# A change to a kernel

A Trainium2 kernel in raw Bass. Each change is traced through the code before it is run; then its result is given, and at the end why.

## The inputs

From the reference program:

~~~python
kernel_name = 'mk_lm_tower_d1_tok_ids1024_r4_413bc0'
~~~

The reference program's inputs, by name, type and shape:

~~~text
x: int32 [8, 512]
L0_tok_embed_table: float32 [500, 256]
L0_tok_conv_w: float32 [256, 1, 31]
L0_tok_conv_b: float32 [256]
L0_attn_w_qkv: float32 [256, 3072]
L0_attn_w_out: float32 [1024, 256]
L0_attn_b_out: float32 [256]
L0_ffn_router_w: float32 [8, 256]
L0_ffn_w1: float32 [256, 3072]
L0_ffn_w2: float32 [3072, 256]
~~~

## The kernel

This version passes the check below. Parts that the changes do not touch are left out, as marked.

~~~python
from contextlib import ExitStack
from dataclasses import dataclass
from typing import Callable
import concourse.bass as bass
from concourse import mybir
F32 = mybir.dt.float32
F32R = mybir.dt.float32r
BF16 = mybir.dt.bfloat16
I32 = mybir.dt.int32
U32 = mybir.dt.uint32
ALU = mybir.AluOpType
ACT = mybir.ActivationFunctionType
AX = mybir.AxisListType.X
P = 128
BATCHES, SEQ, DIM = 8, 512, 256
TOKENS = BATCHES * SEQ
TAPS = 31
PAD = TAPS // 2
HEADS, DH = 16, 64
INNER = HEADS * DH
SCALE = DH ** -0.5
EPS = 1e-5
BLK = 32
CG = P // BLK
NBLK = SEQ // BLK
GROUPS = DIM // CG
SETS = GROUPS // 4
WIN = 2 * BLK
PITCH = 64
KC = DIM // P
TT = SEQ // P
PAIRS = INNER // P
# ... lines 33 to 39 stand in the diff
WIDTHS = [NARROW_W] * 4 + [MAXW] * 4
NARROW = sum(w == NARROW_W for w in WIDTHS)
WIDE = EXPERTS - NARROW
FC = MAXW // P
TOPK = 2
QROWS = TOKENS + P
FILLER_ROW = EXPERTS * QROWS
ROW = DIM + 2
TILES = TOKENS * TOPK // P + EXPERTS - 1
AHEAD = 2
SLOTS = 8
TABLE = -(-TILES // SLOTS) * SLOTS
FILLERS = TABLE - TOKENS * TOPK // P
TURN = 2
RING = 4
TOTAL_W = sum(WIDTHS)
@dataclass
class Programs:
    sync: Callable
    gpsimd: Callable
    scalar: Callable
    vector: Callable
    tensor: Callable
    queued: object = None
    stored: object = None
class Batch:
    def __init__(self, n, par, half):
        self.n, self.par, self.half = n, par, half
    def nth(self, per, k):
        return self.n * per + k
    def is_first(self, count):
        return self.n < count
class Dispatch:
    def __init__(self, sbuf, sem):
        self.filler = sbuf("filler", [P, ROW])
        self.filler_at = sbuf("filler_at", [P, FILLERS, 2], I32)
        self.count = sbuf("count", [P, EXPERTS])
        self.count_i = sbuf("count_i", [P, EXPERTS], I32)
        self.tiles = sbuf("tiles", [P, EXPERTS])
        self.upto = sbuf("upto", [P, EXPERTS, EXPERTS])
# ... lines 80 to 85 left out
        self.consts, self.filler_ready, self.ends_ready, self.filled, self.chain, self.ready = (sem(n) for n in (
            "table_consts", "filler_ready", "ends_ready", "filled", "table_chain", "table_ready"))
def wait_apart(engine, sem, value, passed):
    engine.wait_ge(sem, value)
    engine.sem_inc(passed, 1)
def unless_none(fn):
    def part(b, *args):
        if b is not None:
            fn(b, *args)
    return part
def head_at(a, r):
    return 4 * (a // 2) + 2 * r + a % 2
def on_all(vector):
    return vector.partition_broadcast(P)
def tower(nc, x, embeddings, conv_w, conv_b, w_qkv, w_out, b_out, router_w, w1, w2, out):
    top = ExitStack()
    with top:
        bank = [top.enter_context(nc.psum_tensor(f"bank{i}", [P, 512], F32)) for i in range(8)]
        def sem(name):
            return top.enter_context(nc.semaphore(name))
        def sbuf(stack, name, shape, dt=F32):
            return stack.enter_context(nc.sbuf_tensor(name, shape, dt))
        taps_d = nc.dram_tensor("taps_d", [DIM + 1, PITCH], F32).ap()
        h_d = nc.dram_tensor("h_d", [TOKENS, DIM], F32).ap()
        queue_d = nc.dram_tensor("queue_d", [FILLER_ROW + FILLERS * P, ROW], F32).ap()
        ident = sbuf(top, "ident", [P, P])
        base = sbuf(top, "base", [P, EXPERTS])
        base0 = sbuf(top, "base0", [P, EXPERTS])
        store = sbuf(top, "store", [P, 3, TOTAL_W])
        table = Dispatch(lambda *args: sbuf(top, *args), sem)
        w1_first = sbuf(top, "w1_first", [P, 2, EXPERTS * MAXW], F32R)
        wqk_hi, wqk_lo = (w1_first[:, n].rearrange("p (k n) -> p k n", k=KC) for n in range(2))
        with ExitStack() as early:
            second_half = sbuf(early, "second_half", [P, 2 * EXPERTS * MAXW])[:]
        w1_second = sbuf(top, "w1_second", [P, 2, EXPERTS * MAXW], F32R)
        w1_parts = (w1_first, w1_second)
        w1_hi_ready, w1_lo_ready, w1_zero = (sem(n) for n in ("w1_hi_ready", "w1_lo_ready", "w1_zero"))
        h_stored = sem("h_stored")
        loaded = [sem(f"loaded{i}") for i in range(2)]
        raw_in = [sem(f"raw_in{n}") for n in range(4)]
        with ExitStack() as attn_ctx:
            wv_t = sbuf(attn_ctx, "wv_t", [P, PAIRS, DIM])
            wo = sbuf(attn_ctx, "wo", [P, PAIRS, DIM])
            bo_all = sbuf(attn_ctx, "bo_all", [P, DIM])
            h_in = sbuf(attn_ctx, "h_in", [P, 2, TT, DIM])
# ... lines 131 to 137 stand in the diff
                       w1_parts, w1_hi_ready, w1_lo_ready, w1_zero)
        with ExitStack() as ctx:
            expert_work = experts(nc, ctx, sem, bank, ident, store, raw_in, table, queue_d, out, w1_parts, w1_lo_ready,
                                  w1_zero, attending.queued, attending.stored)
            with nc.Block() as block:
                @block.sync
                def _(sp):
                    attending.sync(sp)
                    expert_work.sync(sp)
                @block.gpsimd
                def _(pool):
                    attending.gpsimd(pool)
                    expert_work.gpsimd(pool)
                @block.scalar
                def _(act):
                    attending.scalar(act)
                    expert_work.scalar(act)
                @block.vector
                def _(dve):
                    attending.vector(dve)
                    expert_work.vector(dve)
                @block.tensor
                def _(pe):
# ... lines 161 to 167 stand in the diff
    rows = second_half.rearrange("p (i c) -> p i c", c=DIM)
    turned = sbuf("turned", [P, 4, 4, NBLK + 1, BATCHES])
    taps = sbuf("taps", [P, KC, TAPS])
    padded = sbuf("padded", [P, KC, PITCH])
    zeros = sbuf("zeros", [1, PITCH])
    windows = sbuf("windows", [P, GROUPS, WIN])
    banded = sbuf("banded", [P, 2, 16, CG, WIN])
    same_ch = sbuf("same_ch", [P, CG])
    head_rows = sbuf("head_rows", [P, 1])
    tail_rows = sbuf("tail_rows", [P, 1])
    cb_all = sbuf("cb_all", [P, DIM])
    rw = sbuf("rw", [EXPERTS, DIM])
# ... lines 180 to 192 stand in the diff
    taps_out, gathered, zeros_ready = (sem(n) for n in ("taps_out", "gathered", "zeros_ready"))
    windows_in = [sem(f"windows_in{q}") for q in range(4)]
    padded_zero, padded_ready, ident_zero, ident_ready, masks_ready = (sem(n) for n in (
        "padded_zero", "padded_ready", "ident_zero", "ident_ready", "masks_ready"))
    rows_turned, turned_ready, banded_ready, conv_done, conv_added = (sem(n) for n in (
        "rows_turned", "turned_ready", "banded_ready", "conv_done", "conv_added"))
    wqk_hi_ready, wqk_lo_ready, wv_turned, wv_copied = (sem(n) for n in (
        "wqk_hi_ready", "wqk_lo_ready", "wv_turned", "wv_copied"))
    def load_windows(eng, q):
        width = 16 * PITCH
# ... lines 203 to 208 stand in the diff
            parts.append((src[:, INNER:].rearrange("p (j r x d) -> p r j x d", r=2, x=2, d=DH)[:, r],
                          dst[:, INNER:].rearrange("p (j x r d) -> p r j x d", r=2, x=2, d=DH)[:, r]))
        return parts
    with nc.Block() as block:
        @block.sync
        def _(sp):
            sp.dma_start(ids[:], x).then_inc(ids_in, 16)
            sp.dma_start(taps[:], conv_w.rearrange("(p a) o k -> p a (o k)", a=KC)).then_inc(taps_in, 16)
            sp.wait_ge(zeros_ready, 1)
            sp.dma_start(taps_d[DIM:DIM + 1, :], zeros[:]).then_inc(taps_out, 16)
            sp.wait_ge(padded_ready, 1)
            sp.dma_start(taps_d[0:DIM, :].rearrange("(p a) j -> p a j", a=KC), padded[:]).then_inc(taps_out, 16)
            sp.wait_ge(taps_out, 32)
            load_windows(sp, 0)
            load_windows(sp, 1)
            sp.dma_start(wv, w_qkv.rearrange("(k p) n -> p k n", p=P)[:, :, 2 * INNER:3 * INNER]
                         ).then_inc(wv_in, 16)
# ... lines 226 to 231 stand in the diff
                    sp.dma_start(wo[DH * r:DH * r + DH, c::2],
                                 w_out.rearrange("(j r c e) n -> r c e j n", r=2, c=2, e=DH)[r, c]
                                 ).then_inc(wo_in, 16)
            sp.dma_start(bo_all[:], on_all(b_out)).then_inc(wo_in, 16)
            sp.wait_ge(wo_in, 80)
            sp.wait_ge(conv_added, SETS)
            for b in range(2):
                sp.dma_start(h_in[:, b], stored_h(store, b).rearrange("s (i t c) -> s i t c", t=TT, c=DIM)
                             ).then_inc(loaded[b], 16)
        @block.gpsimd
        def _(pool):
            nc.gpsimd.memset(ident[:], 0.0).then_inc(ident_zero, 1)
            pool.wait_ge(ident_zero, 1)
            nc.gpsimd.affine_select(out=ident[:], in_=ident[:], compare_op=ALU.not_equal, fill=1.0, base=0,
                                    pattern=[[-1, P]], channel_multiplier=1).then_inc(ident_ready, 1)
            nc.gpsimd.iota(word_no[:], [[P, VC]], base=0, channel_multiplier=1,
                           allow_small_or_imprecise_dtypes=True).then_inc(word_no_ready, 1)
            pool.wait_ge(ids_in, 16)
            for i in range(GATHERED):
                pool.indirect_dma_start(out=rows[:, BLK - 1 - i, :], out_offset=None, in_=embeddings,
                                        in_offset=bass.IndirectOffsetOnAxis(ap=ids[:, i:i + 1].bitcast(U32), axis=0)
                                        ).then_inc(gathered, 16)
            for k in range(KC):
                pool.wait_ge(wqk_hi_ready, k + 1)
                for (src, high), (_, low) in zip(by_rows(wqk[:, k], wqk_hi[:, k]), by_rows(wqk[:, k], wqk_lo[:, k])):
                    last = nc.gpsimd.tensor_tensor(low, src, high.bitcast(F32), ALU.subtract)
# ... lines 258 to 282 stand in the diff
                    last = nc.scalar.activation(high, src, ACT.Copy)
                last.then_inc(wqk_hi_ready, 1)
            make_banded(2)
            make_banded(3)
        @block.vector
        def _(dve):
            nc.vector.memset(words[:, VC - 1], 0.0).then_inc(words_zero, 1)
            nc.vector.memset(padded[:], 0.0).then_inc(padded_zero, 1)
            nc.vector.memset(zeros[:], 0.0).then_inc(zeros_ready, 1)
            dve.wait_ge(padded_zero, 1)
            dve.wait_ge(taps_in, 16)
            nc.vector.tensor_copy(padded[:, :, PITCH - TAPS:PITCH], taps[:, :, ::-1]).then_inc(padded_ready, 1)
            dve.wait_ge(ident_ready, 1)
            nc.vector.tensor_reduce(same_ch[:], ident[:].rearrange("p (i c) -> p c i", c=CG), AX, ALU.add
                                    ).then_inc(masks_ready, 1)
            nc.vector.tensor_reduce(tail_rows[:], ident[:, P - CG * PAD:P], AX, ALU.add).then_inc(masks_ready, 1)
            nc.vector.tensor_reduce(head_rows[:], ident[:, 0:P - CG * PAD], AX, ALU.add).then_inc(masks_ready, 1)
# ... lines 300 to 315 stand in the diff
                dst = turned[:, s % 4]
                nc.vector.tensor_copy(dst[:, :, 1:NBLK], src[:, :, 1:NBLK])
                nc.vector.tensor_scalar(dst[:, :, 0], src[:, :, 0], head_rows[:, 0:1], None, ALU.mult)
                nc.vector.tensor_scalar(dst[:, :, NBLK], src[:, :, 0], tail_rows[:, 0:1], None, ALU.mult
                                        ).then_inc(turned_ready, 1)
            def add_bias(s):
                dve.wait_ge(conv_done, s + 1)
                if s == 0:
                    dve.wait_ge(bias_in, 16)
                src = bank[4 + s % 4][:].rearrange("p (g c o) -> p g c o", g=4, c=CG)
                dst = h[:].rearrange("p o (c g) -> p g c o", c=CG)[:, 4 * s:4 * s + 4]
                bias = cb_all[:].rearrange("p (c g) -> p g c", c=CG)[:, 4 * s:4 * s + 4].unsqueeze(3
                    ).to_broadcast([P, 4, CG, BLK])
                nc.vector.tensor_tensor(dst, src, bias, ALU.add).then_inc(conv_added, 1)
            dve.wait_ge(ids_in, 16)
# ... lines 331 to 340 stand in the diff
                                      bank[n][:].rearrange("p (a k) -> p a k", a=2)).then_inc(wv_copied, 1)
# ... lines 342 to 348 stand in the diff
            for s in range(SETS):
                if s + 2 < SETS:
                    take_turned(s + 2)
                add_bias(s)
        @block.tensor
        def _(pe):
            def turn(s):
                if s >= 4:
                    pe.wait_ge(turned_ready, s - 3)
                else:
                    pe.wait_ge(wv_copied, s + 1)
                for g in range(4):
                    last = nc.tensor.transpose(bank[s % 4][:, P * g:P * g + P],
                                               rows.rearrange("p i (c g) -> p g (i c)", c=CG)[:, 4 * s + g],
                                               ident[:])
                last.then_inc(rows_turned, 1)
# ... lines 365 to 371 stand in the diff
                for g in range(4):
                    o = bank[4 + s % 4][:, P * g:P * g + P]
                    cols = turned[:, s % 4, g].rearrange("p s b -> p (s b)")
                    m = banded[:, (s // 4) % 2, 4 * (s % 4) + g]
                    nc.tensor.matmul(o, cols[:, 0:P], m[:, :, BLK:WIN], start=True, stop=False)
                    last = nc.tensor.matmul(o, cols[:, BATCHES:BATCHES + P], m[:, :, 0:BLK],
# ... lines 378 to 405 stand in the diff
                    for k in range(KC):
                        last = nc.tensor.transpose(bank[n][:, 256 * a + P * k:256 * a + P * k + P],
# ... lines 408 to 418 stand in the diff
            for s in range(SETS):
                if s + 2 < SETS:
                    turn(s + 2)
                conv(s)
def raw_piece(weights, n):
    w1, w2 = weights
    if n < KC:
        return w1.rearrange("(k p) n -> k p n", p=P)[n]
    return w2.rearrange("(h c p) n -> h p c n", p=P, h=2)[n - KC]
def raw_place(store, n):
    return store[:, n % 3] if n < KC else store[:, n % 3].rearrange("p (c n) -> p c n", n=DIM)
def stored_h(store, b):
    return store[b::BATCHES].rearrange("p a n -> p (a n)")[:, 0:BLK * DIM]
def store_h(sp, h_d, store, b):
    return sp.dma_start(h_d.rearrange("(b s o) c -> s b (o c)", b=BATCHES, o=BLK)[:, b], stored_h(store, b))
def piece(store, n, dst):
    r = store[:, n % 3]
    if n < KC:
        own = NARROW * NARROW_W
        return [(r[:, 0:own].rearrange("p (e w) -> p e w", w=NARROW_W),
                 dst[:, WIDE * MAXW:].rearrange("p (e w) -> p e w", w=MAXW)[:, :, 0:NARROW_W]),
                (r[:, own:], dst[:, 0:WIDE * MAXW])]
    r = r.rearrange("p (c n) -> p c n", n=DIM)
    if n == KC:
        return [(r[:, 0:8].rearrange("p (e c) n -> p e (c n)", c=2),
                 dst[:, WIDE * FC:].rearrange("p (e c) n -> p e (c n)", c=FC)[:, :, 0:2 * DIM]),
                (r[:, 8:12], dst[:, 0:4])]
    return [(r, dst[:, 4:WIDE * FC])]
def attend(nc, ctx, sem, bank, ident, base, base0, rw_t, w1, w2, h_d, store, h_in, loaded, h_stored, raw_in,
           table, queue_d, out, second_half, wqk_hi, wqk_lo, wv_t, wo, bo_all,
           w1_parts, w1_hi_ready, w1_lo_ready, w1_zero):
    def sbuf(name, shape, dt=F32):
        return ctx.enter_context(nc.sbuf_tensor(name, shape, dt))
    res = sbuf("res", [P, 2, TT, DIM])
    xn = sbuf("xn", [P, TT, DIM])
    xt_hi = sbuf("xt_hi", [P, 2, KC, SEQ], F32R)
    xt_lo = sbuf("xt_lo", [P, 2, KC, SEQ], F32R)
    q = second_half.rearrange("p (b t n) -> p b t n", b=2, t=TT)
    q_max = sbuf("q_max", [P, 2, 8])
    q_sum = sbuf("q_sum", [P, 2, 8])
# ... lines 459 to 491 left out
    before = sbuf("before", [P, P], BF16)
# ... lines 493 to 495 left out
    stored = [sem(f"stored{i}") for i in range(2)]
    consts_pool = sem("consts_pool")
    ln_chain, stats_ready, var_ready, rstd_ready, xn_ready = (
        sem(n) for n in ("ln_chain", "stats_ready", "var_ready", "rstd_ready", "xn_ready"))
    res_ready, qk_psum, xt_hi_ready, xt_lo_ready, q_chain = (
        sem(n) for n in ("res_ready", "qk_psum", "xt_hi_ready", "xt_lo_ready", "q_chain"))
    q_shifted, q_exp_ready, q_inv_ready, q_ready, k_max_ready = (
        sem(n) for n in ("q_shifted", "q_exp_ready", "q_inv_ready", "q_ready", "k_max_ready"))
    k_exp_ready, k_psum, k_ready, tail_chain, tail_psum = (
        sem(n) for n in ("k_exp_ready", "k_psum", "k_ready", "tail_chain", "tail_psum"))
    ctx_ready, g_ready, m_hi_ready, m_lo_ready, res_added = (
        sem(n) for n in ("ctx_ready", "g_ready", "m_hi_ready", "m_lo_ready", "res_added"))
    stats2_ready, var2_ready, rstd2_ready, row_ready, x2t_ready = (
        sem(n) for n in ("stats2_ready", "var2_ready", "rstd2_ready", "row_ready", "x2t_ready"))
    prob_exp_ready, counted_ready, rank_psum, slots_ready, queued = (
        sem(n) for n in ("prob_exp_ready", "counted_ready", "rank_psum", "slots_ready", "queued"))
    route_chain, logits_psum, logits_ready, dve_passed, pool_passed, pe_passed = (
        sem(n) for n in ("route_chain", "logits_psum", "logits_ready", "dve_passed", "pool_passed", "pe_passed"))
    QK_USES, Q_UNITS, TAIL_USES = 2 + 2 * TT + PAIRS, 2 * TT, 12
    LN_LINKS, Q_LINKS, TAIL_LINKS, BEST_LINKS, ROUTE_LINKS = 1, 2 * Q_UNITS, 2, 6, 15
    def qk_bank(use):
        return bank[use % 3]
    def k_bank(c):
        return bank[3 + c % 2]
    def tail_bank(use):
        return bank[5 + use % 3]
    def steps(engine, step):
        batches = [Batch(n, n % 2, n // 2) for n in range(BATCHES)]
        def at(n):
            return batches[n] if 0 <= n < BATCHES else None
        for n in range(-1, BATCHES + 2):
            step(at(n), at(n - 1), at(n + 1), at(n - 2))
    def sync(sp):
        @unless_none
        def load(b):
            if b.is_first(2):
                if b.n == 1:
                    for later in range(2, BATCHES):
                        store_h(sp, h_d, store, later).then_inc(h_stored, 16)
# ... lines 535 to 537 left out
            if b.is_first(3):
                sp.wait_ge(h_stored, 16 * (BATCHES - 2))
                for par in range(2):
                    sp.wait_ge(loaded[par], 16)
            sp.dma_start(h_in[:, b.par], h_d[b.n * SEQ:b.n * SEQ + SEQ, :].rearrange("(p t) c -> p t c", t=TT)
                         ).then_inc(loaded[b.par], 16)
            if b.is_first(3) and b.n == 2:
                for n in range(3):
                    sp.dma_start(raw_place(store, n), raw_piece((w1, w2), n)).then_inc(raw_in[n], 16)
                sp.wait_ge(table.filler_ready, 3)
                sp.dma_start(out[TOKENS:TOKENS + P, :], table.filler[:, 0:DIM]).then_inc(table.filled, 16)
                sp.dma_start(queue_d[FILLER_ROW:, :].rearrange("(k p) n -> p k n", p=P),
                             table.filler[:].unsqueeze(1).to_broadcast([P, FILLERS, ROW])).then_inc(table.filled, 16)
# ... lines 551 to 563 left out
        sp.dma_start(raw_place(store, 3), raw_piece((w1, w2), 3)).then_inc(raw_in[3], 16)
        sp.wait_ge(table.ends_ready, 1)
        for e in range(EXPERTS):
            at = sp.value_load(table.end_i[0:1, e:e + 1], min_val=0, max_val=FILLER_ROW)
            sp.dma_start(queue_d[bass.ds(at, P), :], table.filler[:]).then_inc(table.filled, 16)
    def gpsimd(pool):
# ... lines 570 to 583 left out
        nc.gpsimd.memset(table.upto[:], 1.0).then_inc(table.consts, 1)
# ... lines 585 to 587 left out
        nc.gpsimd.affine_select(out=table.upto[:], in_=table.upto[:], compare_op=ALU.is_ge, fill=0.0, base=0,
# ... lines 589 to 599 left out
        def residual(b):
            pool.wait_ge(loaded[b.par], (b.half + 1) * 16)
# ... lines 602 to 606 left out
            nc.gpsimd.tensor_tensor(res[:, b.par], h_in[:, b.par],
                                    bo_all[:].unsqueeze(1).to_broadcast([P, TT, DIM]), ALU.add
# ... lines 609 to 621 left out
        def q_norm(b, u):
            pool.wait_ge(q_inv_ready, b.nth(Q_UNITS, u + 1))
            v = q[:, b.par, u // 2, 512 * (u % 2):512 * (u % 2) + 512].rearrange("p (h d) -> p h d", d=DH)
            nc.gpsimd.tensor_tensor(v, v, q_inv[:, b.par, u].unsqueeze(2).to_broadcast([P, 8, DH]), ALU.mult
# ... lines 626 to 636 left out
        def w1_pads(last):
            pool.wait_ge(qk_psum, BATCHES * QK_USES)
            pool.wait_ge(tail_psum, last.nth(TAIL_USES, 2))
            for kk in range(KC):
                for part in range(2):
                    pad = w1_parts[kk][:, part].bitcast(F32)[:, WIDE * MAXW:]
# ... lines 643 to 660 left out
    def scalar(act):
        def copy(dst, src, waits, done):
            for s, v in waits:
                act.wait_ge(s, v)
            nc.scalar.activation(dst, src, ACT.Copy).then_inc(done, 1)
# ... lines 666 to 704 left out
        def w1_high(last, kk):
# ... lines 706 to 708 left out
            for src, dst in piece(store, kk, w1_parts[kk][:, 0]):
                done = nc.scalar.activation(dst, src, ACT.Copy)
# ... lines 711 to 751 left out
    def vector(dve):
# ... lines 753 to 760 left out
        def ln_stats(b):
            dve.wait_ge(loaded[b.par], (b.half + 1) * 16)
            for t in range(TT):
                last = nc.vector.bn_stats(stats[:, t], h_in[:, b.par, t])
# ... lines 765 to 769 left out
        def ln_apply(b):
# ... lines 771 to 773 left out
            for t in range(TT):
                last = nc.vector.tensor_scalar(xn[:, t], h_in[:, b.par, t], mean_var[:, t, 0:1], rstd[:, t:t + 1],
                                               ALU.subtract, ALU.mult)
            last.then_inc(xn_ready, 1)
        @unless_none
        def xt_low(b, kk):
            dve.wait_ge(xt_hi_ready, b.nth(KC, kk + 1))
            nc.vector.tensor_tensor(xt_lo[:, b.par, kk], qk_bank(kk)[:], xt_hi[:, b.par, kk].bitcast(F32),
                                    ALU.subtract).then_inc(xt_lo_ready, 1)
        @unless_none
        def q_shift(b, u):
# ... lines 785 to 789 left out
            nc.vector.tensor_tensor(v, src, q_max[:, u % 2].unsqueeze(2).to_broadcast([P, 8, DH]), ALU.subtract
# ... lines 791 to 806 left out
        def context_take(b, n):
# ... lines 808 to 811 left out
            nc.vector.tensor_tensor(context[:, 4 * n:4 * n + 4],
                                    tail_bank(n)[:, 0:4 * DH].rearrange("p (a d) -> p a d", a=4),
                                    k_inv[:, 4 * n:4 * n + 4].unsqueeze(2).to_broadcast([P, 4, DH]), ALU.mult
                                    ).then_inc(ctx_ready, 1)
        @unless_none
        def m_low(b):
            dve.wait_ge(m_hi_ready, b.nth(1, 1))
            nc.vector.tensor_tensor(m_lo[:], tail_bank(6)[:].rearrange("p (a n) -> p a n", a=2),
                                    m_hi[:].bitcast(F32), ALU.subtract).then_inc(m_lo_ready, 1)
# ... lines 821 to 838 left out
        def ln2_apply(b):
# ... lines 840 to 842 left out
            for t in range(TT):
                last = nc.vector.tensor_scalar(row[:, t, :, 0:DIM],
                                               res[:, b.par, t].unsqueeze(1).to_broadcast([P, TOPK, DIM]),
                                               mean_var2[:, t, 0:1], rstd2[:, t:t + 1], ALU.subtract, ALU.mult)
            last.then_inc(row_ready, 1)
        @unless_none
        def route_best(b):
# ... lines 850 to 863 left out
            full = [P, TOPK * TT, EXPERTS]
            then(nc.vector.tensor_tensor(
                which[:], expert_no[:].unsqueeze(1).to_broadcast(full),
                best_atf[:].rearrange("p c t -> p (c t)").unsqueeze(2).to_broadcast(full), ALU.is_equal))
# ... lines 868 to 871 left out
        def route_slots(b):
# ... lines 873 to 878 left out
            then(nc.vector.tensor_tensor(place[:], rank[:, 0:TT], base[:].unsqueeze(1).to_broadcast(
# ... lines 880 to 884 left out
            nc.vector.tensor_tensor(row[:, :, :, DIM], best[:, :, 0:TOPK],
                                    top_sum[:].unsqueeze(2).to_broadcast([P, TT, TOPK]), ALU.mult)
            then(nc.vector.tensor_copy(row[:].bitcast(I32)[:, :, :, DIM + 1],
                                       token_no[:].unsqueeze(2).to_broadcast([P, TT, TOPK])))
# ... lines 889 to 897 left out
        def w1_low(last, kk):
            dve.wait_ge(w1_hi_ready, kk + 1)
            hi, lo = (piece(store, kk, w1_parts[kk][:, part]) for part in range(2))
            for (src, high), (_, dst) in zip(hi, lo):
                done = nc.vector.tensor_tensor(dst, src, high.bitcast(F32), ALU.subtract)
# ... lines 903 to 950 left out
        space, at = x2_t[:].rearrange("p k n -> p (k n)"), [0]
        def taken(rows, n):
            at[0] += n
            return space[0:rows, at[0] - n:at[0]]
# ... lines 955 to 959 left out
        chained(nc.vector.tensor_tensor(table.count[:], base[:], base0[:], ALU.subtract))
# ... lines 961 to 967 left out
        chained(nc.vector.tensor_tensor(upto_tiles, table.upto[:], table.tiles[:].unsqueeze(1).to_broadcast(
            [P, EXPERTS, EXPERTS]), ALU.mult))
        chained(nc.vector.tensor_reduce(table.end[:], upto_tiles, AX, ALU.add))
        full = [1, TABLE, EXPERTS]
        chained(nc.vector.tensor_tensor(passed, table.end[0:1].unsqueeze(1).to_broadcast(full),
                                     table.tile_no[:].unsqueeze(2).to_broadcast(full), ALU.is_le))
        chained(nc.vector.tensor_reduce(expert_f, passed, AX, ALU.add))
        chained(nc.vector.tensor_tensor(passed, passed, table.tiles[0:1].unsqueeze(1).to_broadcast(full),
                                        ALU.mult))
        chained(nc.vector.tensor_reduce(start_f, passed, AX, ALU.add))
        chained(nc.vector.tensor_tensor(start_f, table.tile_no[:], start_f, ALU.subtract))
# ... lines 979 to 995 left out
    def tensor(pe):
        pe.wait_ge(consts_pool, 9)
        def first(b):
            return b.is_first(1)
        def qk_free(b, use):
            prev = use - 3
            if prev < 0:
                if first(b):
# ... lines 1004 to 1015 left out
        def tail_free(b, use):
            prev = use - 3
            if prev < 0 and first(b):
# ... lines 1019 to 1022 left out
        def xt(b, kk):
            pe.wait_ge(xn_ready, b.nth(1, 1))
            qk_free(b, kk)
            for t in range(TT):
                last = nc.tensor.transpose(qk_bank(kk)[:, P * t:P * t + P], xn[:, t, P * kk:P * kk + P], ident[:])
# ... lines 1028 to 1036 left out
        def q_unit(b, u):
# ... lines 1038 to 1042 left out
            split_product(qk_bank(2 + u)[:], [
                (xt_hi[:, b.par, kk, t:t + P], xt_lo[:, b.par, kk, t:t + P],
                 wqk_hi[:, kk, c:c + 512], wqk_lo[:, kk, c:c + 512]) for kk in range(KC)]
            ).then_inc(qk_psum, 1)
        @unless_none
        def k_unit(b, c):
            qk_free(b, 10 + c)
            w = slice(INNER + P * c, INNER + P * c + P)
            split_product(qk_bank(10 + c)[:], [
                (wqk_hi[:, kk, w], wqk_lo[:, kk, w], xt_hi[:, b.par, kk], xt_lo[:, b.par, kk])
                for kk in range(KC)]).then_inc(qk_psum, 1)
        @unless_none
        def k_turn(b, c):
            pe.wait_ge(k_exp_ready, b.nth(PAIRS, c + 1))
            if c >= 2 or not first(b):
                pe.wait_ge(k_ready, b.nth(PAIRS, c - 1))
            for t in range(TT):
                last = nc.tensor.transpose(k_bank(c)[:, P * t:P * t + P], k_exps[:, c % 2, P * t:P * t + P],
                                           ident[:])
# ... lines 1062 to 1077 left out
        def g_of(b, n):
# ... lines 1079 to 1082 left out
            for i in range(2):
                for x in range(2):
                    for r in range(2):
                        a = 4 * n + 2 * i + x
                        last = nc.tensor.matmul(
                            tail_bank(2 + 2 * n + r)[DH * x:DH * x + DH, DIM * i:DIM * i + DIM],
                            context[DH * r:DH * r + DH, a], wo[DH * r:DH * r + DH, a], start=True, stop=True,
# ... lines 1090 to 1092 left out
        def m_of(b):
            pe.wait_ge(g_ready, b.nth(4, 4))
            tail_free(b, 6)
            for kk in range(KC):
                for a in range(PAIRS):
                    last = nc.tensor.matmul(tail_bank(6)[:, DIM * kk:DIM * kk + DIM],
                                            wv_t[:, a, P * kk:P * kk + P], g[:, a],
# ... lines 1100 to 1114 left out
        def x2_turn(b):
            pe.wait_ge(row_ready, b.nth(1, 1))
            for kk in range(KC):
                tail_free(b, 9 + kk)
                for t in range(TT):
                    last = nc.tensor.transpose(tail_bank(9 + kk)[:, P * t:P * t + P],
                                               row[:, t, 0, P * kk:P * kk + P], ident[:])
                last.then_inc(tail_psum, 1)
        @unless_none
        def router(b):
            pe.wait_ge(x2t_ready, b.nth(KC, KC))
            tail_free(b, 11)
            for kk in range(KC):
                for t in range(TT):
                    last = nc.tensor.matmul(tail_bank(11)[COLS * t:COLS * t + COLS, 2 * P:3 * P], rw_t[:, kk],
# ... lines 1130 to 1133 left out
        def router_turn(b):
            pe.wait_ge(logits_ready, b.nth(1, 1))
            nc.tensor.transpose(tail_bank(11)[:, 0:P], logits_t, ident[:]).then_inc(tail_psum, 1)
        @unless_none
        def ranks(b):
            pe.wait_ge(counted_ready, b.nth(1, 1))
            for t in range(TT + 1):
                o = tail_bank(11)[:, P + EXPERTS * t:P + EXPERTS * t + EXPERTS]
                terms = [(every, s) for s in range(t)] + [(before, t)] * (t < TT)
                for n, (a, s) in enumerate(terms):
# ... lines 1144 to 1185 left out
def experts(nc, ctx, sem, bank, ident, store, raw_in, table, queue_d, out, w1_parts, w1_lo_ready, w1_zero, queued, stored):
    def sbuf(name, shape, dt=F32):
        return ctx.enter_context(nc.sbuf_tensor(name, shape, dt))
    w2_hi = sbuf("w2_hi", [P, EXPERTS * FC, DIM], F32R)
    w2_lo = sbuf("w2_lo", [P, EXPERTS * FC, DIM], F32R)
    rows = sbuf("queue_rows", [P, SLOTS, ROW])
# ... lines 1192 to 1199 left out
    rows_in = [sem(f"rows_in{i}") for i in range(SLOTS)]
    pads_zero = sem("pads_zero")
    w2_hi_ready, w2_lo_ready, x_turned, x_hi_ready, x_lo_ready, up_done, relu_ready, act_ready = (sem(n) for n in (
        "w2_hi_ready", "w2_lo_ready", "x_turned", "x_hi_ready", "x_lo_ready", "up_done", "relu_ready", "act_ready"))
    act_turned, a_hi_ready, a_lo_ready, down_done, y_ready, may_add = (sem(n) for n in (
        "act_turned", "a_hi_ready", "a_lo_ready", "down_done", "y_ready", "may_add"))
    row_used, sp_passed = (sem(n) for n in ("row_used", "sp_passed"))
    added = [sem(f"added{i}") for i in range(RING)]
# ... lines 1208 to 1215 left out
    def all_turns(engine, step):
        words = []
        for first in range(0, TILES + AHEAD, TURN):
            if first % SLOTS == 0 and first < TILES:
                words.append(engine.value_load(table.word_of[0:1, first // SLOTS:first // SLOTS + 1], min_val=0,
                                               max_val=EXPERTS ** SLOTS - 1))
            oldest = max(first - AHEAD, 0)
            with engine.If(((words[oldest // SLOTS] >> (3 * (oldest % SLOTS))) & (EXPERTS - 1)) < WIDE):
                for j in range(first, first + TURN):
                    step(words, j // SLOTS, j % SLOTS, MAXW)
            with engine.Else():
                for j in range(first, first + TURN):
                    step(words, j // SLOTS, j % SLOTS, NARROW_W)
    def sync(sp):
# ... lines 1230 to 1234 left out
        def load(j, at):
            if j >= SLOTS:
                sp.wait_ge(row_used, j - SLOTS + 1)
            sp.dma_start(rows[:, j % SLOTS], queue_d[bass.ds(at, P), :]).then_inc(rows_in[j % SLOTS], 16)
# ... lines 1239 to 1256 left out
    def gpsimd(pool):
# ... lines 1258 to 1268 left out
        for r, s in enumerate(added):
            pool.wait_ge(s, 16 * len(range(r, TILES, RING)))
    def scalar(act):
        def w2_high(n):
            act.wait_ge(raw_in[n], 16)
            for src, dst in piece(store, n, w2_hi):
                last = nc.scalar.activation(dst, src, ACT.Copy)
            last.then_inc(w2_hi_ready, 1)
        def x_high(j, u):
            need(act, x_turned, j + 1)
            need(act, up_done, j - 1)
            nc.scalar.activation(x_hi[:, u % 2], bank[u % 2][:, 0:DIM], ACT.Copy).then_inc(x_hi_ready, 1)
        def take_relu(j, u, width):
            need(act, up_done, j + 1)
            need(act, act_ready, j - 1)
            nc.scalar.activation(relu[:, u % 2, 0:width], bank[2 + u % 2][:, 0:width], ACT.Relu
                                 ).then_inc(relu_ready, 1)
        def act_high(j, u, width):
            need(act, act_turned, j + 1)
            need(act, down_done, j - 1)
            nc.scalar.activation(a_hi[:, u % 2, 0:width], bank[4 + u % 2][:, 0:width], ACT.Copy
                                 ).then_inc(a_hi_ready, 1)
        def take_y(turn, u):
            need(act, down_done, turn * SLOTS + u + 1)
            need(act, added[u % RING], adds_before(turn, u) * 16)
            nc.scalar.activation(y[:, u % RING], bank[6 + u % 2][:, 0:DIM], ACT.Copy).then_inc(y_ready, 1)
        def step(words, turn, u, width):
# ... lines 1296 to 1311 left out
    def vector(dve):
        def w2_low(n):
            dve.wait_ge(w2_hi_ready, n - 1)
            for (src, hi), (_, dst) in zip(piece(store, n, w2_hi), piece(store, n, w2_lo)):
                last = nc.vector.tensor_tensor(dst, src, hi.bitcast(F32), ALU.subtract)
            last.then_inc(w2_lo_ready, 1)
        def x_low(j, u):
            need(dve, x_hi_ready, j + 1)
            nc.vector.tensor_tensor(x_lo[:, u % 2], bank[u % 2][:, 0:DIM], x_hi[:, u % 2].bitcast(F32),
                                    ALU.subtract).then_inc(x_lo_ready, 1)
        def take_token(turn, u):
            need(dve, added[u % RING], adds_before(turn - 1, u + RING) * 16)
            nc.vector.tensor_copy(token_at[:, u:u + 1], rows[:, u, DIM + 1:ROW].bitcast(U32)
                                  ).then_inc(row_used, 1)
        def square(j, u, width):
            need(dve, relu_ready, j + 1)
            need(dve, act_turned, j - 1)
            nc.vector.scalar_tensor_tensor(out=act_w[:, u % 2, 0:width], in0=relu[:, u % 2, 0:width],
                                           scalar=rows[:, u, DIM:DIM + 1], in1=relu[:, u % 2, 0:width],
                                           op0=ALU.mult, op1=ALU.mult).then_inc(act_ready, 1)
        def act_low(j, u, width):
            need(dve, a_hi_ready, j + 1)
            nc.vector.tensor_tensor(a_lo[:, u % 2, 0:width], bank[4 + u % 2][:, 0:width],
                                    a_hi[:, u % 2, 0:width].bitcast(F32), ALU.subtract).then_inc(a_lo_ready, 1)
        def step(words, turn, u, width):
# ... lines 1337 to 1351 left out
    def tensor(pe):
        def x_turn(j, u, slot, turn):
            need(pe, rows_in[slot], (turn + 1) * 16)
            need(pe, x_lo_ready, j - 1)
            for k in range(KC):
                last = nc.tensor.transpose(bank[u % 2][:, P * k:P * k + P], rows[:, slot, P * k:P * k + P],
                                           ident[:])
# ... lines 1359 to 1366 left out
        def up(j, u, e, width):
# ... lines 1368 to 1370 left out
            split_product(bank[2 + u % 2][:, 0:width], [
# ... lines 1372 to 1374 left out
        def act_turn(j, u, width):
            need(pe, act_ready, j + 1)
            need(pe, a_lo_ready, j - 1)
            for f in range(width // P):
                last = nc.tensor.transpose(bank[4 + u % 2][:, P * f:P * f + P], act_w[:, u % 2, P * f:P * f + P],
                                           ident[:])
            last.then_inc(act_turned, 1)
        def down(j, u, e, width):
# ... lines 1383 to 1386 left out
            at = [bass.ds(e * (FC * DIM) + f * DIM, DIM) for f in range(chunks)]
            split_product(bank[6 + u % 2][:, 0:DIM], [
                (a_hi[:, u % 2, P * f:P * f + P], a_lo[:, u % 2, P * f:P * f + P], hi[:, at[f]], lo[:, at[f]])
                for f in range(chunks)], 3 * chunks).then_inc(down_done, 1)
        def expert_at(words, j):
            return (words[j // SLOTS] >> (3 * (j % SLOTS))) & (EXPERTS - 1)
        def step(words, turn, u, width):
            j = turn * SLOTS + u
            if j < TILES:
                up(j, u, expert_at(words, j), width)
# ... lines 1397 to 1403 left out
            if 2 <= j <= TILES + 1:
                down(j - 2, u, expert_at(words, j - 2), width)
# ... lines 1406 to 1414 left out
def kernel(**inputs):
# ... lines 1416 to 1420 left out
    for name in _INS:
# ... lines 1422 to 1426 left out
        args.append(nc.dram_tensor(f"in_{name}", a.shape, mybir.dt.from_np(a.dtype), kind="ExternalInput").ap())
# ... lines 1428 to 1431 left out
~~~

## The check

Each version is built for the chip and then run in the instruction-level simulator with its race detector on. The run must end, and the outputs must be finite and agree with the reference within bounds. A version can fail by a data race, a semaphore race, a deadlock, NaN or inf, wrong values, a read of memory that it has not written, or a refusal by the build. The simulator fills memory that was never written with NaN and refuses most reads of bytes that still belong to an earlier tile.

## Change 1, to the kernel above

~~~diff
--- before.py
+++ after.py
@@ -33,7 +33,8 @@
 COLS = P // TT
 VOCAB = 500
 VC = -(-VOCAB // P)
-PICKED = 10
+PICKED = 14
+HOTS = 12
 GATHERED = BLK - PICKED
 EXPERTS = 8
 NARROW_W, MAXW = 256, 512
@@ -131,7 +132,7 @@
             rw_t = sbuf(attn_ctx, "rw_t", [P, KC, COLS])
             with ExitStack() as conv_ctx:
                 convolve(nc, conv_ctx, sem, bank, ident, x, embeddings, conv_w, conv_b, w_qkv, w_out, b_out,
-                         taps_d, store, h_in, loaded, router_w, rw_t, second_half, wqk_hi, wqk_lo, wv_t, wo, bo_all)
+                         taps_d, store, h_in, loaded, router_w, rw_t, w1_first, second_half, wqk_hi, wqk_lo, wv_t, wo, bo_all)
             with ExitStack() as ctx:
                 attending = attend(nc, ctx, sem, bank, ident, base, base0, rw_t, w1, w2, h_d, store, h_in, loaded, h_stored, raw_in,
                        table, queue_d, out, second_half, wqk_hi, wqk_lo, wv_t, wo, bo_all,
@@ -161,7 +162,7 @@
                     attending.tensor(pe)
                     expert_work.tensor(pe)
 def convolve(nc, ctx, sem, bank, ident, x, embeddings, conv_w, conv_b, w_qkv, w_out, b_out,
-             taps_d, store, h_in, loaded, router_w, rw_t, second_half, wqk_hi, wqk_lo, wv_t, wo, bo_all):
+             taps_d, store, h_in, loaded, router_w, rw_t, w1_first, second_half, wqk_hi, wqk_lo, wv_t, wo, bo_all):
     def sbuf(name, shape, dt=F32):
         return ctx.enter_context(nc.sbuf_tensor(name, shape, dt))
     ids = sbuf("ids", [P, BLK], I32)
@@ -180,13 +181,17 @@
     h = store[:].rearrange("p a n -> p (a n)")[:, 0:BLK * DIM].rearrange("p (o c) -> p o c", c=DIM)
     wqk = sbuf("wqk", [P, KC, 2 * INNER])
     wv = h_in[:].rearrange("p b t c -> p (b t c)").rearrange("p (k n) -> p k n", k=KC)
-    spare = store[:].rearrange("p a n -> p (a n)")
-    words = spare[:, 0:VC * DIM].rearrange("p (k c) -> p k c", k=VC)
-    hot = spare[:, VC * DIM:VC * DIM + 2 * VC * P].rearrange("p (n k t) -> p n k t", n=2, k=VC)
+    words = store[:].rearrange("p a n -> p (a n)")[:, 0:VC * DIM].rearrange("p (k c) -> p k c", k=VC)
+    spare = w1_first[:].rearrange("p a n -> p (a n)")
+    words_hi, words_lo = (spare[:, n * VC * DIM:(n + 1) * VC * DIM].rearrange("p (k c) -> p k c", k=VC)
+                          for n in range(2))
+    hot = spare[:, 2 * VC * DIM:2 * VC * DIM + HOTS * VC * P].rearrange("p (n k t) -> p n k t", n=HOTS, k=VC)
+    touched = sbuf("touched", [1, PITCH])
     ids_f = sbuf("ids_f", [P, BLK])
     word_no = sbuf("word_no", [P, VC])
     words_zero, words_in, ids_ready, word_no_ready, ids_spread, hot_ready, picked_psum, picked = (sem(n) for n in (
         "words_zero", "words_in", "ids_ready", "word_no_ready", "ids_spread", "hot_ready", "picked_psum", "picked"))
+    words_hi_ready, words_lo_ready = (sem(n) for n in ("words_hi_ready", "words_lo_ready"))
     ids_in, taps_in, bias_in, wqk_in, wv_in, wo_in = (sem(n) for n in (
         "ids_in", "taps_in", "bias_in", "wqk_in", "wv_in", "wo_in"))
     rw_in, rw_turned, rw_copied = (sem(n) for n in ("rw_in", "rw_turned", "rw_copied"))
@@ -203,6 +208,8 @@
         src = bass.AP(taps_d.tensor, 16 * q * PITCH, [[1, BLK], [GROUPS * PITCH, CG], [1, width]])
         eng.dma_start(windows[:, 16 * q:16 * q + 16, :].rearrange("p g w -> p (g w)"), src
                       ).then_inc(windows_in[q], 16)
+    def spread_at(n):
+        return bank[4 + n // 4][:, P * (n % 4):P * (n % 4) + P]
     def by_rows(src, dst):
         parts = [(src[:, 0:INNER], dst[:, 0:INNER])]
         for r in range(2):
@@ -226,6 +233,8 @@
             sp.dma_start(rw[:], router_w).then_inc(rw_in, 16)
             sp.dma_start(cb_all[:], on_all(conv_b)).then_inc(bias_in, 16)
             sp.wait_ge(gathered, 16 * GATHERED)
+            load_windows(sp, 2)
+            load_windows(sp, 3)
             sp.dma_start(wqk[:], w_qkv.rearrange("(k p) n -> p k n", p=P)[:, :, 0:2 * INNER]).then_inc(wqk_in, 16)
             for r in range(2):
                 for c in range(2):
@@ -258,25 +267,44 @@
                 last.then_inc(wqk_lo_ready, 1)
         @block.scalar
         def _(act):
-            act.wait_ge(words_zero, 1)
             whole = VOCAB // P
             act.dma_start(words[:, 0:whole], embeddings[0:whole * P].rearrange("(k p) c -> p k c", p=P)
                           ).then_inc(words_in, 16)
+            act.wait_ge(words_zero, 1)
             act.dma_start(words[0:VOCAB - whole * P, whole], embeddings[whole * P:VOCAB]).then_inc(words_in, 16)
-            act.wait_ge(taps_out, 32)
-            load_windows(act, 2)
-            load_windows(act, 3)
-            def make_banded(q):
-                act.wait_ge(windows_in[q], 16)
-                if q >= 2:
-                    act.wait_ge(conv_done, 4 * (q - 1))
-                for c in range(CG):
+            act.wait_ge(zeros_ready, 1)
+            nc.scalar.activation(touched[:], zeros[:], ACT.Copy)
+            def make_banded(q, first=0, upto=CG):
+                if first == 0:
+                    act.wait_ge(windows_in[q], 16)
+                    if q >= 2:
+                        act.wait_ge(conv_done, 4 * (q - 1))
+                for c in range(first, upto):
                     last = nc.scalar.activation(banded[:, q % 2, :, c, :], windows[:, 16 * q:16 * q + 16, :],
                                                 ACT.Copy, scale=same_ch[:, c:c + 1])
-                last.then_inc(banded_ready, 1)
+                if upto == CG:
+                    last.then_inc(banded_ready, 1)
+            def take_picked(pair):
+                act.wait_ge(picked_psum, pair + 1)
+                at = PICKED - 2 - 2 * pair
+                nc.scalar.activation(rows[:, at:at + 2, :], bank[pair][:].rearrange("p (n c) -> p n c", n=2),
+                                     ACT.Copy).then_inc(picked, 1)
+            act.wait_ge(words_in, 32)
+            for n in range(2):
+                nc.scalar.activation(words_hi[:, 2 * n:2 * n + 2], words[:, 2 * n:2 * n + 2], ACT.Copy
+                                     ).then_inc(words_hi_ready, 1)
+            take_picked(0)
+            take_picked(1)
             act.wait_ge(masks_ready, 3)
-            make_banded(0)
-            make_banded(1)
+            make_banded(0, 0, 2)
+            take_picked(2)
+            make_banded(0, 2)
+            take_picked(3)
+            make_banded(1, 0, 2)
+            take_picked(4)
+            make_banded(1, 2)
+            take_picked(5)
+            take_picked(6)
             act.wait_ge(wqk_in, 16)
             for k in range(KC):
                 for src, high in by_rows(wqk[:, k], wqk_hi[:, k]):
@@ -300,16 +328,17 @@
             dve.wait_ge(masks_ready, 3)
             def take_hot(n):
                 dve.wait_ge(ids_spread, n + 1)
-                if n >= 2:
-                    dve.wait_ge(picked_psum, n - 1)
+                if n >= HOTS:
+                    dve.wait_ge(picked_psum, (n - HOTS) // 2 + 1)
                 full = [P, VC, P]
-                nc.vector.tensor_tensor(hot[:, n % 2], bank[5 + n % 2][:, 0:P].unsqueeze(1).to_broadcast(full),
+                nc.vector.tensor_tensor(hot[:, n % HOTS], spread_at(n).unsqueeze(1).to_broadcast(full),
                                         word_no[:].unsqueeze(2).to_broadcast(full), ALU.is_equal
                                         ).then_inc(hot_ready, 1)
-            def take_picked(n):
-                dve.wait_ge(picked_psum, n + 1)
-                nc.vector.tensor_copy(rows[:, PICKED - 1 - n, :], bank[7 if n % 2 else 4][:, 0:DIM]
-                                      ).then_inc(picked, 1)
+            def split_words(n):
+                dve.wait_ge(words_hi_ready, n + 1)
+                k = slice(2 * n, 2 * n + 2)
+                nc.vector.tensor_tensor(words_lo[:, k], words[:, k], words_hi[:, k].bitcast(F32), ALU.subtract
+                                        ).then_inc(words_lo_ready, 1)
             def take_turned(s):
                 dve.wait_ge(rows_turned, s + 1)
                 src = bank[s % 4][:].rearrange("p (g s b) -> p g s b", g=4, s=NBLK)
@@ -331,10 +360,10 @@
             nc.vector.tensor_copy(ids_f[:], ids[:]).then_inc(ids_ready, 1)
             dve.wait_ge(word_no_ready, 1)
             take_hot(0)
-            for n in range(PICKED):
-                if n + 1 < PICKED:
-                    take_hot(n + 1)
-                take_picked(n)
+            split_words(0)
+            split_words(1)
+            for n in range(1, PICKED):
+                take_hot(n)
             for n in range(4):
                 dve.wait_ge(wv_turned, n + 1)
                 nc.vector.tensor_copy(wv_t[:, 2 * n:2 * n + 2, :],
@@ -342,7 +371,7 @@
             dve.wait_ge(rw_turned, 1)
             nc.vector.memset(rw_t[:, :, EXPERTS:COLS], 0.0).then_inc(rw_copied, 1)
             nc.vector.tensor_copy(rw_t[:, :, 0:EXPERTS],
-                                  bank[4][:, 0:KC * EXPERTS].rearrange("p (k e) -> p k e", k=KC)
+                                  bank[7][:, 0:KC * EXPERTS].rearrange("p (k e) -> p k e", k=KC)
                                   ).then_inc(rw_copied, 1)
             take_turned(0)
             take_turned(1)
@@ -365,7 +394,7 @@
             def conv(s):
                 pe.wait_ge(turned_ready, s + 1)
                 pe.wait_ge(banded_ready, s // 4 + 1)
-                if s == 0:
+                if s == 3:
                     pe.wait_ge(rw_copied, 2)
                 if s >= 4:
                     pe.wait_ge(conv_added, s - 3)
@@ -378,28 +407,28 @@
                                             start=False, stop=True)
                 last.then_inc(conv_done, 1)
             def spread(n):
-                if n >= 2:
-                    pe.wait_ge(hot_ready, n - 1)
                 i = GATHERED + n
-                nc.tensor.matmul(bank[5 + n % 2][:, 0:P], ids_f[:, i:i + 1].to_broadcast([P, P]), ident[:],
+                nc.tensor.matmul(spread_at(n), ids_f[:, i:i + 1].to_broadcast([P, P]), ident[:],
                                  start=True, stop=True).then_inc(ids_spread, 1)
             def pick(n):
                 pe.wait_ge(hot_ready, n + 1)
-                if n >= 2:
-                    pe.wait_ge(picked, n - 1)
-                for k in range(VC):
-                    last = nc.tensor.matmul(bank[7 if n % 2 else 4][:, 0:DIM], hot[:, n % 2, k], words[:, k],
-                                            start=(k == 0), stop=(k == VC - 1))
-                last.then_inc(picked_psum, 1)
+                upper = DIM * (1 - n % 2)
+                for part, words_part in enumerate((words_hi, words_lo)):
+                    if n == 0:
+                        pe.wait_ge(words_lo_ready if part else words_hi_ready, 2)
+                    for k in range(VC):
+                        last = nc.tensor.matmul(bank[n // 2][:, upper:upper + DIM], hot[:, n % HOTS, k],
+                                                words_part[:, k], start=(part == 0 and k == 0),
+                                                stop=(part == 1 and k == VC - 1))
+                if n % 2:
+                    last.then_inc(picked_psum, 1)
             pe.wait_ge(ident_ready, 1)
             pe.wait_ge(ids_ready, 1)
-            spread(0)
-            spread(1)
-            pe.wait_ge(words_in, 32)
+            for n in range(PICKED):
+                spread(n)
             for n in range(PICKED):
                 pick(n)
-                if n + 2 < PICKED:
-                    spread(n + 2)
+            pe.wait_ge(picked, 4)
             pe.wait_ge(wv_in, 16)
             for n in range(4):
                 for a in range(2):
@@ -408,11 +437,11 @@
                                                    wv[:, k, P * (2 * n + a):P * (2 * n + a) + P], ident[:])
                 last.then_inc(wv_turned, 1)
             pe.wait_ge(rw_in, 16)
-            pe.wait_ge(picked, PICKED)
             for k in range(KC):
-                last = nc.tensor.transpose(bank[4][:, EXPERTS * k:EXPERTS * k + EXPERTS], rw[:, P * k:P * k + P],
+                last = nc.tensor.transpose(bank[7][:, EXPERTS * k:EXPERTS * k + EXPERTS], rw[:, P * k:P * k + P],
                                            ident[0:EXPERTS, 0:EXPERTS])
             last.then_inc(rw_turned, 1)
+            pe.wait_ge(picked, PICKED // 2)
             pe.wait_ge(gathered, 16 * GATHERED)
             turn(0)
             turn(1)
~~~

### Trace

1. The hunks in order.
- Constants: `PICKED` goes from 10 to 14, so `GATHERED` = 18. `HOTS` = 12 is new.
- `w1_first` is passed to `convolve` (call and signature).
- Buffers: `words` stays in `store`. `words_hi`, `words_lo` and a 12-slot `hot` are F32R views of `w1_first`. New are `touched`, `words_hi_ready` and `words_lo_ready`.
- `spread_at(n)` is bank `4 + n // 4`, columns `128 * (n % 4)` onward.
- Sync: `load_windows` 2 and 3 move here, after `gathered`.
- Scalar: the first `words` DMA moves above `words_zero`; a copy into `touched`; `make_banded` is split; `take_picked(pair)` reads `bank[pair]`; two `words_hi` copies.
- Vector: `take_hot` reads `spread_at(n)`; `split_words` is new; `rw_t` is read from bank 7.
- Tensor: the `rw_copied` wait moves to `s == 3`; `spread` loses its `hot_ready` wait; `pick` writes `bank[n // 2]`; the `picked` waits become 4 and 7; the `rw` transposes go to bank 7.

2. Space in `w1_first`. `EXPERTS * MAXW` = 4096, so a partition holds 8192 elements. `VC` = 4. `words_hi` takes 0..1023, `words_lo` 1024..2047, and `hot` takes 12 × 512 = 6144, from 2048 to 8191. The fit is exact. `touched` adds 256 bytes.

3. Do these views collide with `wqk_hi` (0..4095) and `wqk_lo` (4096..8191), which are the same bytes? Scalar writes `wqk_hi` after `take_picked(6)`, which waits for `picked_psum` ≥ 7. That increment sits on the last matmul of `pick(13)`. The Trainium skill, TensorE: Matmul & The Clock Gate, states that matmuls complete in program order, so every tensor read of the three views is over. The vector accesses precede `hot_ready` and `words_lo_ready`, which `pick` waited on. GpSimd writes `wqk_lo` behind `wqk_hi_ready`, so the chain covers it too.

4. Who writes `words` first? The memset covers `words[:, 3]`. The first DMA writes chunks 0..2 (`whole` = 3), which are disjoint from it. The second writes partitions 0..115 of chunk 3 after `words_zero`. Scalar waits for `words_in` ≥ 32, the sum of both DMAs. `split_words(n)` waits for `words_hi_ready` ≥ n + 1, raised only by scalar in order. `pick(0)` waits for 2 on both semaphores. Every byte is written before it is read.

5. Operands. `words_hi` is written by a scalar Copy into F32R, `words_lo` and `hot` by vector `tensor_tensor`. Both matmul operands in `pick` come from `spare` and are F32R. `take_hot` has one PSUM tensor input. No DMA writes an F32R destination. The Trainium skill does not say more about F32R outputs. The `touched` copy reads `zeros` after `zeros_ready` ≥ 1, and the sync DMA also only reads it.

6. The spread banks. n = 0..3 write bank 4, n = 4..7 bank 5, n = 8..11 bank 6, and n = 12, 13 bank 7, each on all 128 partitions. The removed lines were `if n >= 2: pe.wait_ge(hot_ready, n - 1)`, with banks 5 and 6 alternating. In the old code `spread(n + 2)` followed `pick(n)`, which had waited for `hot_ready` ≥ n + 1, so a bank was rewritten only after its read. The loop is now `for n in range(PICKED): spread(n)` with no wait inside.

7. Does anything order `take_hot(0)` against `spread(1)`? `take_hot(0)` waits for `ids_spread` ≥ 1 and reads bank 4, columns 0..127. Earlier vector waits are `padded_zero`, `taps_in`, `ident_ready`, `masks_ready`, `ids_in` and `word_no_ready`, none raised by tensor. `spread(1)`, `spread(2)` and `spread(3)` write columns 128..511 of bank 4 and wait for no vector read of that bank. The first tensor wait on `hot_ready` is in `pick(0)`, after all fourteen. The columns are disjoint, but the Trainium skill, PSUM — Partial Sum Buffer, states that two engines on one bank and quadrant collide at disjoint columns too, and that the guard must be by bank. No printed semaphore orders this pair in either direction. The same gap shows at n = 4 (waits for 5; spreads 5..7 write bank 5), n = 8, and n = 12 (waits for 13; `spread(13)` writes bank 7). Only n = 3, 7, 11 and 13 wait for their whole bank. In practice the later spreads may finish first, since vector has two `split_words` before `take_hot(1)`, but that is timing and not order.

8. The pick banks against the spread banks. n = 0..7 use banks 0..3, with columns 256..511 for even n and 0..255 for odd n. `pick(8)` writes bank 4 after `hot_ready` ≥ 9, which covers reads 0..3. `pick(10)` writes bank 5 after ≥ 11, covering 4..7. `pick(12)` writes bank 6 after ≥ 13, covering 8..11. Each bank is free when reused. The even group ends before the odd group starts, so the second `start` clears bits only of a finished sum.

9. Row placement. Pair 0 has `at` = 12: row 12 takes columns 0..255 (n = 1) and row 13 takes n = 0, matching `PICKED - 1 - n`. Pair 6 has `at` = 0, with n = 13 in row 0. The gather fills rows 31 down to 14. `take_picked(pair)` waits for `picked_psum` ≥ pair + 1, after both halves, while tensor moves to the next bank.

10. Slot reuse in `hot`. n = 12 takes slot 0 and n = 13 slot 1; both wait for `picked_psum` ≥ 1, raised after `pick(1)`. `pick(1)` needs only `hot_ready` ≥ 2 and the split words, so no cycle forms.

11. Later bank users. The `wv` transposes write banks 0..3 after `picked` ≥ 4. The `rw` transposes write bank 7 after `pick(13)` waited for `hot_ready` ≥ 14. `conv(3)` is the first to write bank 7 again and waits for `rw_copied` ≥ 2. `conv(0..2)` write banks 4..6 after `picked` ≥ 7, the final count. `h` overwrites `words` in `add_bias`, behind `conv_done`, long after step 4's reads.

12. Deadlock? `take_picked(2..6)` need only vector and tensor progress. `make_banded(0)` and `make_banded(1)` need windows 0 and 1, loaded early by sync. Windows 2 and 3 are issued after the sync wait `taps_out` ≥ 32 and `gathered` ≥ 288. `banded_ready` still rises once per q, on the last chunk. Every wait has a reachable source.

13. Weighing. The byte-level orders in steps 3, 4 and 8 to 11 all close on printed waits, and the indices agree. The open point is step 7: a vector read and tensor writes of one PSUM bank with no ordering, absent on every schedule and met at `take_hot(0)`, early in the run. If the detector judged only bytes or real overlap in time, the version would likely pass. The forecast is a PSUM bank conflict on bank 4 between `take_hot(0)` and `spread(1..3)`.

Verdict before the run: it fails with a data race (chance of passing: 36 in 100).

### Result

The version failed with a data race.

~~~text
PsumBankConflict: PSUM bank conflict (core 0): DVE READ(bank4) and the earlier PE WRITE(bank4) both use PSUM bank 4, partitions 0-31, and nothing orders them: the earlier instruction is PE instruction #4 and engine DVE is only synchronized with PE instructions through #1.
Prior Instruction I-367 :  PE Matmult out=[dt.float32@bank4_set+384:[[512, 128], [1, 128]]] in=[dt.float32@ident_set:[[128, 128], [1, 128]], dt.float32@ids_f_set+21:[[32, 128], [0, 128]]] start_tensor_calc=True stop_tensor_calc=True tile_size=(128, 128) tile_position=(0, 0)  update:S[ids_spread]++1
Current Instruction I-219 : DVE TensorTensor wait:S[ids_spread]>=1 out=[dt.float32r@w1_first_set+2048:[[8192, 128], [1, 512]]] in=[dt.float32@bank4_set:[[512, 128], [0, 4], [1, 128]], dt.float32@word_no_set:[[4, 128], [1, 4], [0, 128]]] op=AluOpType.is_equal  update:S[hot_ready]++1
~~~

## Trying a fix

Step 7 found this fault: I-219 is `take_hot(0)`, whose `ids_spread` >= 1 covers only PE #1, and I-367, PE #4, writes bank 4 from column 384, so it is `spread(3)`. Each `take_hot` must wait for its bank's last spread: 4, 8, 12 or 14.

~~~diff
--- before.py
+++ after.py
@@ -328,5 +328,5 @@
             dve.wait_ge(masks_ready, 3)
             def take_hot(n):
-                dve.wait_ge(ids_spread, n + 1)
+                dve.wait_ge(ids_spread, min(4 * (n // 4) + 4, PICKED))
                 if n >= HOTS:
                     dve.wait_ge(picked_psum, (n - HOTS) // 2 + 1)
~~~

Every spread into a bank now completes before the vector engine reads that bank, and `min` keeps the last target at 14, which is reachable. The fourteen spreads wait for nothing raised by `take_hot`, so no cycle forms. Later picks already wait for the bank's last read. No buffer or semaphore is added. What remains is a fault hidden behind the first, such as a wrong value or a conflict in left-out lines; a pass is likely. Chance of passing: 87 in 100.

The patched version passed the check.

The run confirms that the detector accepts vector reads of banks 4 to 7 behind `ids_spread` ≥ 4, 8, 12 or 14; the patched version was not run on a chip. The patch cures the fault. "Each `take_hot` must wait" is too strong if it asks for a wait of its own in each. Before the patch n = 0, 1, 2, 4, 5, 6, 8, 9 and 10 lacked the order, but the longer wait is needed only at n = 0, 4 and 8, since the later reads of each bank inherit it; n = 12 has it through `picked_psum` ≥ 1. Given up is the overlap of those nine reads with their bank's later spreads.

## Why change 1 failed

The Trainium skill, PSUM — Partial Sum Buffer, gives the rule: two engines on one bank and quadrant collide at different addresses too, so the guard is by bank. The original kernel put one spread at a time in a bank, alternated banks 5 and 6, and held `spread(n)` behind `hot_ready` ≥ n - 1. On a chip, by the same page, accesses that overlap in time bring status 1004 and mostly wrong reads (not run).

The trace in hindsight. Step 7 decided it, naming `take_hot(0)` against `spread(1..3)` on bank 4.

Step 7 is false twice. "The same gap shows at … n = 12": `take_hot(12)` also waits for `picked_psum` ≥ 1, raised after `pick(1)`, behind all fourteen spreads. "Only n = 3, 7, 11 and 13": n = 12 is covered too, five in all. By the code the gaps at n = 4 and 8 were real, and the patched version closes them as well.

The result settles step 13's doubt: between two engines in PSUM, the detector judges ordering by bank and quadrant, not bytes. Step 5 left F32R outputs open; the patched version keeps them and passes.

To carry over. When several matmul outputs are packed into one PSUM bank and quadrant, check that each access by another engine is ordered, before or after, against every write into that bank and quadrant, not just against the write of its own columns.
